# Two table gathers replaced by one-hot bf16 matmuls, with the per-tile vector work split into field halves and the PSUM tensors regrouped

A Trainium2 kernel in raw Bass, reviewed for correctness before it was run.

## The reference

~~~python
import numpy as np
import jax
import jax.numpy as jnp
def _softmax(x, axis=-1):
    return jax.nn.softmax(x, axis=axis)
def _gelu(x):
    return jax.nn.gelu(x, approximate=True)
def _silu(x):
    return jax.nn.silu(x)
def _sigmoid(x):
    return jax.nn.sigmoid(x)
def _layernorm(x, axis=-1, eps=1e-05):
    m = jnp.mean(x, axis=axis, keepdims=True)
    v = jnp.var(x, axis=axis, keepdims=True)
    return (x - m) / jnp.sqrt(v + eps)
def _scatter_add(tgt, idx, src, axis=0):
    return tgt.at[idx].add(src)
def _segment_sum(src, seg, n):
    return jax.ops.segment_sum(src, seg, n)
kernel_name = 'mk_dlrm_tower_d1_rec_r8_f7dd68'
def setup_inputs(seed: int=0):
    np.random.seed(seed)
    _w = jnp.asarray
    def _rec_inputs():
        import jax
        import jax.numpy as jnp
        _tk = jax.random.key(seed)
        dense_ctx = jax.random.normal(jax.random.fold_in(_tk, 190), (2048, 16), jnp.float32)
        ids = jnp.stack([jax.random.randint(jax.random.fold_in(_tk, 200 + f), (2048,), 0, v, jnp.int32) for f, v in enumerate([12500, 1000, 1250, 125000, 1250, 12500, 125000, 125000, 12500, 1000, 12500, 1000, 1000, 12500, 1000, 125000, 125000, 1000, 1250, 12500, 12500, 1000, 1000, 1250, 1250, 125000])], axis=1)
        tbl_0 = 0.05 * jax.random.normal(jax.random.fold_in(_tk, 500 + 0), (12500, 32), jnp.float32)
        tbl_1 = 0.05 * jax.random.normal(jax.random.fold_in(_tk, 500 + 1), (1000, 32), jnp.float32)
        tbl_2 = 0.05 * jax.random.normal(jax.random.fold_in(_tk, 500 + 2), (1250, 32), jnp.float32)
        tbl_3 = 0.05 * jax.random.normal(jax.random.fold_in(_tk, 500 + 3), (125000, 32), jnp.float32)
        tbl_4 = 0.05 * jax.random.normal(jax.random.fold_in(_tk, 500 + 4), (1250, 32), jnp.float32)
        tbl_5 = 0.05 * jax.random.normal(jax.random.fold_in(_tk, 500 + 5), (12500, 32), jnp.float32)
        tbl_6 = 0.05 * jax.random.normal(jax.random.fold_in(_tk, 500 + 6), (125000, 32), jnp.float32)
        tbl_7 = 0.05 * jax.random.normal(jax.random.fold_in(_tk, 500 + 7), (125000, 32), jnp.float32)
        tbl_8 = 0.05 * jax.random.normal(jax.random.fold_in(_tk, 500 + 8), (12500, 32), jnp.float32)
        tbl_9 = 0.05 * jax.random.normal(jax.random.fold_in(_tk, 500 + 9), (1000, 32), jnp.float32)
        tbl_10 = 0.05 * jax.random.normal(jax.random.fold_in(_tk, 500 + 10), (12500, 32), jnp.float32)
        tbl_11 = 0.05 * jax.random.normal(jax.random.fold_in(_tk, 500 + 11), (1000, 32), jnp.float32)
        tbl_12 = 0.05 * jax.random.normal(jax.random.fold_in(_tk, 500 + 12), (1000, 32), jnp.float32)
        tbl_13 = 0.05 * jax.random.normal(jax.random.fold_in(_tk, 500 + 13), (12500, 32), jnp.float32)
        tbl_14 = 0.05 * jax.random.normal(jax.random.fold_in(_tk, 500 + 14), (1000, 32), jnp.float32)
        tbl_15 = 0.05 * jax.random.normal(jax.random.fold_in(_tk, 500 + 15), (125000, 32), jnp.float32)
        tbl_16 = 0.05 * jax.random.normal(jax.random.fold_in(_tk, 500 + 16), (125000, 32), jnp.float32)
        tbl_17 = 0.05 * jax.random.normal(jax.random.fold_in(_tk, 500 + 17), (1000, 32), jnp.float32)
        tbl_18 = 0.05 * jax.random.normal(jax.random.fold_in(_tk, 500 + 18), (1250, 32), jnp.float32)
        tbl_19 = 0.05 * jax.random.normal(jax.random.fold_in(_tk, 500 + 19), (12500, 32), jnp.float32)
        tbl_20 = 0.05 * jax.random.normal(jax.random.fold_in(_tk, 500 + 20), (12500, 32), jnp.float32)
        tbl_21 = 0.05 * jax.random.normal(jax.random.fold_in(_tk, 500 + 21), (1000, 32), jnp.float32)
        tbl_22 = 0.05 * jax.random.normal(jax.random.fold_in(_tk, 500 + 22), (1000, 32), jnp.float32)
        tbl_23 = 0.05 * jax.random.normal(jax.random.fold_in(_tk, 500 + 23), (1250, 32), jnp.float32)
        tbl_24 = 0.05 * jax.random.normal(jax.random.fold_in(_tk, 500 + 24), (1250, 32), jnp.float32)
        tbl_25 = 0.05 * jax.random.normal(jax.random.fold_in(_tk, 500 + 25), (125000, 32), jnp.float32)
        _rk = jax.random.fold_in(_tk, 7)
        W_top1 = 0.0606339 * jax.random.normal(jax.random.fold_in(_tk, 801), (272, 512), jnp.float32)
        W_top2 = 0.0441942 * jax.random.normal(jax.random.fold_in(_tk, 802), (512, 256), jnp.float32)
        W_top3 = 0.0625 * jax.random.normal(jax.random.fold_in(_tk, 803), (256, 1), jnp.float32)
        b_top1 = jnp.zeros((512,), jnp.float32)
        b_top2 = jnp.zeros((256,), jnp.float32)
        return (dense_ctx, ids, tbl_0, tbl_1, tbl_2, tbl_3, tbl_4, tbl_5, tbl_6, tbl_7, tbl_8, tbl_9, tbl_10, tbl_11, tbl_12, tbl_13, tbl_14, tbl_15, tbl_16, tbl_17, tbl_18, tbl_19, tbl_20, tbl_21, tbl_22, tbl_23, tbl_24, tbl_25, W_top1, b_top1, W_top2, b_top2, W_top3)
    dense_ctx, ids, tbl_0, tbl_1, tbl_2, tbl_3, tbl_4, tbl_5, tbl_6, tbl_7, tbl_8, tbl_9, tbl_10, tbl_11, tbl_12, tbl_13, tbl_14, tbl_15, tbl_16, tbl_17, tbl_18, tbl_19, tbl_20, tbl_21, tbl_22, tbl_23, tbl_24, tbl_25, W_top1, b_top1, W_top2, b_top2, W_top3 = _rec_inputs()
    def _L0_rec_setup():
        import jax, jax.numpy as jnp
        import numpy as np
        M_FIELDS = 26
        H1 = 128
        H2 = 128
        BATCH = 256
        EMB_K = 32
        def _cin_layer(x_prev, x0, W, b):
            return jnp.einsum('bik,bjk,hij->bhk', x_prev, x0, W) + b[None, :, None]
        key = jax.random.key(seed)
        k0, k1, k2, k3, k4 = jax.random.split(key, 5)
        inputs = jax.random.normal(k0, (BATCH, M_FIELDS, EMB_K), dtype=jnp.float32)
        W1 = jax.random.normal(k1, (H1, M_FIELDS, M_FIELDS), dtype=jnp.float32) * 0.05
        b1 = jax.random.normal(k2, (H1,), dtype=jnp.float32) * 0.05
        W2 = jax.random.normal(k3, (H2, H1, M_FIELDS), dtype=jnp.float32) * 0.05
        b2 = jax.random.normal(k4, (H2,), dtype=jnp.float32) * 0.05
        return {'inputs': inputs, 'W1': W1, 'b1': b1, 'W2': W2, 'b2': b2}
    _L0_rec_all = _L0_rec_setup()
    _L0_rec_in = {k: v for k, v in _L0_rec_all.items() if k in ('W1', 'b1', 'W2', 'b2')}
    del _L0_rec_all
    return {'dense_ctx': dense_ctx, 'ids': ids, 'tbl_0': tbl_0, 'tbl_1': tbl_1, 'tbl_2': tbl_2, 'tbl_3': tbl_3, 'tbl_4': tbl_4, 'tbl_5': tbl_5, 'tbl_6': tbl_6, 'tbl_7': tbl_7, 'tbl_8': tbl_8, 'tbl_9': tbl_9, 'tbl_10': tbl_10, 'tbl_11': tbl_11, 'tbl_12': tbl_12, 'tbl_13': tbl_13, 'tbl_14': tbl_14, 'tbl_15': tbl_15, 'tbl_16': tbl_16, 'tbl_17': tbl_17, 'tbl_18': tbl_18, 'tbl_19': tbl_19, 'tbl_20': tbl_20, 'tbl_21': tbl_21, 'tbl_22': tbl_22, 'tbl_23': tbl_23, 'tbl_24': tbl_24, 'tbl_25': tbl_25, 'W_top1': W_top1, 'b_top1': b_top1, 'W_top2': W_top2, 'b_top2': b_top2, 'W_top3': W_top3, 'L0_rec_W1': _L0_rec_in['W1'], 'L0_rec_b1': _L0_rec_in['b1'], 'L0_rec_W2': _L0_rec_in['W2'], 'L0_rec_b2': _L0_rec_in['b2']}
def reference(dense_ctx, ids, tbl_0, tbl_1, tbl_2, tbl_3, tbl_4, tbl_5, tbl_6, tbl_7, tbl_8, tbl_9, tbl_10, tbl_11, tbl_12, tbl_13, tbl_14, tbl_15, tbl_16, tbl_17, tbl_18, tbl_19, tbl_20, tbl_21, tbl_22, tbl_23, tbl_24, tbl_25, W_top1, b_top1, W_top2, b_top2, W_top3, L0_rec_W1, L0_rec_b1, L0_rec_W2, L0_rec_b2):
    import jax
    import jax.numpy as jnp
    def _L0_rec_ref(inputs, W1, b1, W2, b2):
        import jax, jax.numpy as jnp
        import numpy as np
        M_FIELDS = 26
        H1 = 128
        H2 = 128
        BATCH = 256
        EMB_K = 32
        def _cin_layer(x_prev, x0, W, b):
            return jnp.einsum('bik,bjk,hij->bhk', x_prev, x0, W) + b[None, :, None]
        x1 = _cin_layer(inputs, inputs, W1, b1)
        x2 = _cin_layer(x1, inputs, W2, b2)
        res = jnp.concatenate([x1, x2], axis=1)
        return jnp.sum(res, axis=-1)
    e = jnp.stack([tbl_0[ids[:, 0]], tbl_1[ids[:, 1]], tbl_2[ids[:, 2]], tbl_3[ids[:, 3]], tbl_4[ids[:, 4]], tbl_5[ids[:, 5]], tbl_6[ids[:, 6]], tbl_7[ids[:, 7]], tbl_8[ids[:, 8]], tbl_9[ids[:, 9]], tbl_10[ids[:, 10]], tbl_11[ids[:, 11]], tbl_12[ids[:, 12]], tbl_13[ids[:, 13]], tbl_14[ids[:, 14]], tbl_15[ids[:, 15]], tbl_16[ids[:, 16]], tbl_17[ids[:, 17]], tbl_18[ids[:, 18]], tbl_19[ids[:, 19]], tbl_20[ids[:, 20]], tbl_21[ids[:, 21]], tbl_22[ids[:, 22]], tbl_23[ids[:, 23]], tbl_24[ids[:, 24]], tbl_25[ids[:, 25]]], axis=1)
    z = _L0_rec_ref(e, L0_rec_W1, L0_rec_b1, L0_rec_W2, L0_rec_b2)
    z = z.reshape(z.shape[0], -1)
    h = jnp.concatenate([z, dense_ctx], axis=1)
    h = jnp.maximum(h @ W_top1 + b_top1, 0.0)
    h = jnp.maximum(h @ W_top2 + b_top2, 0.0)
    y = h @ W_top3
    return y
_drawn_inputs = setup_inputs
def setup_inputs(seed=0):
    import zlib
    import numpy as np
    out = dict(_drawn_inputs(seed))
    spreads = {'b_top1': (0.0, 2.0), 'b_top2': (0.0, 0.8)}
    factors = {'tbl_0': 8.0,
     'tbl_1': 8.0,
     'tbl_2': 8.0,
     'tbl_3': 8.0,
     'tbl_4': 8.0,
     'tbl_5': 8.0,
     'tbl_6': 8.0,
     'tbl_7': 8.0,
     'tbl_8': 8.0,
     'tbl_9': 8.0,
     'tbl_10': 8.0,
     'tbl_11': 8.0,
     'tbl_12': 8.0,
     'tbl_13': 8.0,
     'tbl_14': 8.0,
     'tbl_15': 8.0,
     'tbl_16': 8.0,
     'tbl_17': 8.0,
     'tbl_18': 8.0,
     'tbl_19': 8.0,
     'tbl_20': 8.0,
     'tbl_21': 7.878,
     'tbl_22': 8.0,
     'tbl_23': 8.0,
     'tbl_24': 8.0,
     'tbl_25': 8.0,
     'L0_rec_W1': 8.0,
     'L0_rec_W2': 4.233,
     'dense_ctx': 6.251}
    for name, (base, spread) in spreads.items():
        noise = np.random.default_rng([zlib.crc32(name.encode()), seed]).standard_normal(out[name].shape)
        drawn = base * np.exp(spread * noise) if base else spread * noise
        out[name] = jnp.asarray(drawn.astype(out[name].dtype))
    for name, factor in factors.items():
        out[name] = (out[name] * factor).astype(out[name].dtype)
    return out
~~~

## The kernel before

This version passed the check below.

~~~python
import concourse.bass as bass
from concourse import mybir
from contextlib import ExitStack
FIELDS = 26
EMB = 32
HC = 128
P = 128
QUADS = P // EMB
SLOTS = 2
RING = 4
HALF = FIELDS // 2
B1, B2 = 7, HALF - 7
VARS = FIELDS + 1
ONE = HALF
VW0 = HALF + 1
def tri(n):
    return n * (n + 1) // 2
def tri_row(n, a):
    return a * n - a * (a - 1) // 2
U_T1 = 0
U_T2 = U_T1 + tri(B1)
U_11 = U_T2 + tri(B2)
U_X = U_11 + 1
U_1U = U_X + B1 * B2
U_ROWS = U_1U + HALF
W_T1 = 0
W_T2 = W_T1 + tri(B1)
W_X = W_T2 + tri(B2)
W_ROWS = W_X + B1 * B2
COL_W = U_ROWS
COL_X = COL_W + W_ROWS
COLS = COL_X + HALF * HALF
U_TO_U = 22
U_TO_W = U_X - U_TO_U
W_TO_W = P - W_ROWS - U_TO_W
W_TO_P = W_X - W_TO_W
P_PER = P // W_TO_P
P_TILES = -(-HALF // P_PER)
X_PER = P // HALF
X_TILES = -(-HALF // X_PER)
FIRST_U, FIRST_W, FIRST_P, FIRST_X, M_TILES = 0, 1 + HALF, 2 + 2 * HALF, 2 + 2 * HALF + P_TILES, \
    2 + 2 * HALF + P_TILES + X_TILES
def m_rows(m):
    if m < FIRST_W:
        return U_ROWS + (U_TO_U if m > FIRST_U else 0)
    if m < FIRST_P:
        return P if m < FIRST_P - 1 else W_ROWS
    if m < FIRST_X:
        return W_TO_P * min(P_PER, HALF - P_PER * (m - FIRST_P))
    return HALF * min(X_PER, HALF - X_PER * (m - FIRST_X))
PER_BANK = 512 // (VARS * QUADS)
BANKS = EMB // PER_BANK
FILLS = 2 * BANKS
def dlrm_tower(nc, dense_t, ids, tables, w_top1, b_top1, w_top2, b_top2, w_top3, w1, b1, w2, b2, y):
    fp32 = mybir.dt.float32
    i32 = mybir.dt.int32
    ALU = mybir.AluOpType
    ACT = mybir.ActivationFunctionType
    batch = dense_t.shape[1]
    n_dense = dense_t.shape[0]
    tiles = batch // P
    rows = P
    m1 = w_top1.shape[1] // P
    m2 = w_top2.shape[1] // P
    assert FILLS % RING == 0 and tiles % SLOTS == 0 and 2 * HC + n_dense == w_top1.shape[0]
    assert COLS <= 512 and m1 * rows <= 512 and m2 * rows <= 512
    ctx = ExitStack()
    with ctx:
        def sb(name, shape, dt=fp32):
            return ctx.enter_context(nc.sbuf_tensor(name, shape, dt))
        def ps(name, shape):
            return ctx.enter_context(nc.psum_tensor(name, shape, fp32))
        def sem(name):
            return ctx.enter_context(nc.semaphore(name))
        ids_all = sb("ids_all", [P, tiles, FIELDS], i32)
        idx = [sb(f"idx{s}", [P, FIELDS], i32) for s in range(SLOTS)]
        gath = [sb(f"gath{s}", [P, FIELDS, EMB]) for s in range(SLOTS)]
        emb_t = [sb(f"emb_t{s}", [P, EMB, VARS]) for s in range(SLOTS)]
        diag = [sb(f"diag{s}", [P, EMB, VARS, QUADS]) for s in range(SLOTS)]
        v_space = sb("v_space", [P, FIELDS * COLS])
        v = v_space[:, :].rearrange("p (j c) -> p j c", c=COLS)
        prod = [[sb("prod_u0", [P, EMB, U_ROWS])[:, :, :], sb("prod_w0", [P, EMB, W_ROWS])[:, :, :]],
                [sb("prod_u1", [P, EMB, U_ROWS])[:, :, :],
                 v_space[:, 0:EMB * W_ROWS].rearrange("p (c x) -> p c x", x=W_ROWS)]]
        mom = sb("mom", [P, M_TILES, rows])
        inner = [sb("inner_u", [U_X, HALF, rows]), sb("inner_w", [W_X, HALF, rows])]
        fold_w = sb("fold_w", [P, M_TILES, HC])
        w1_sb = sb("w1_sb", [P, FIELDS, FIELDS])
        w1_pairs = sb("w1_pairs", [P, COLS])
        w2_sb = sb("w2_sb", [P, FIELDS, HC])
        b2_sb = sb("b2_sb", [P, 1])
        b2_k = sb("b2_k", [P, 1])
        ident = sb("ident", [P, P])
        wt1 = sb("wt1", [P, 2, m1 * P])
        wt1_dense = sb("wt1_dense", [n_dense, m1 * P])
        wt2 = sb("wt2", [P, m1, m2 * P])
        wt3 = sb("wt3", [P, m2])
        bt1 = sb("bt1", [P, m1])
        bt2 = sb("bt2", [P, m2])
        dense_sb = sb("dense_sb", [n_dense, rows])
        z_sb = sb("z_sb", [P, 2, rows])
        h1_sb = sb("h1_sb", [P, m1, rows])
        h2_sb = sb("h2_sb", [P, m2, rows])
        y_sb = sb("y_sb", [1, rows])
        bank = [ps(f"bank{i}", [P, 512]) for i in range(RING)]
        z_ps = ps("z_ps", [P, 2, rows])
        h1_ps = ps("h1_ps", [P, m1, rows])
        h2_ps = ps("h2_ps", [P, m2, rows])
        y_ps = ps("y_ps", [1, rows])
        ids_loaded = sem("ids_loaded")
        w1_loaded = sem("w1_loaded")
        w2_loaded = sem("w2_loaded")
        mlp_loaded = sem("mlp_loaded")
        dense_loaded = sem("dense_loaded")
        consts_set = sem("consts_set")
        ident_zeroed = sem("ident_zeroed")
        ident_set = sem("ident_set")
        w1_diag_set = sem("w1_diag_set")
        w1_summed = sem("w1_summed")
        v_filled = sem("v_filled")
        v_copied = sem("v_copied")
        v_added = sem("v_added")
        v_joined = sem("v_joined")
        wt_filled = sem("wt_filled")
        wt_copied = sem("wt_copied")
        b2_scaled = sem("b2_scaled")
        idx_staged = sem("idx_staged")
        tile_begun = sem("tile_begun")
        gathered = [sem(f"gathered{s}") for s in range(SLOTS)]
        transposed = sem("transposed")
        diag_ready = sem("diag_ready")
        prod_ready = [sem("prod_u_ready"), sem("prod_w_ready")]
        bank_filled = sem("bank_filled")
        bank_emptied = sem("bank_emptied")
        u_moved = sem("u_moved")
        w_moved = sem("w_moved")
        p_moved = sem("p_moved")
        x_moved = sem("x_moved")
        z_filled = sem("z_filled")
        z_copied = sem("z_copied")
        h1_filled = sem("h1_filled")
        h1_ready = sem("h1_ready")
        h2_filled = sem("h2_filled")
        h2_ready = sem("h2_ready")
        y_filled = sem("y_filled")
        y_copied = sem("y_copied")
        y_stored = sem("y_stored")
        W1_LOADS, MLP_LOADS = 2, 6
        CONSTS = 3 * SLOTS
        PARTS = 2
        joined_u = v[:, HALF:, COL_X:COL_X + U_ROWS + U_TO_U]
        joined_w = v[:, 0:HALF, COL_X:COL_X + P]
        joined_p = v[:, 0:P_TILES, 0:P_PER * W_TO_P]
        sources = [w1_pairs[:, 0:U_ROWS]] + [joined_u[:, w, :] for w in range(HALF)] \
            + [joined_w[:, u, :] for u in range(HALF)] + [w1_pairs[:, COL_W:COL_X]] \
            + [joined_p[:, p, 0:m_rows(FIRST_P + p)] for p in range(P_TILES)] \
            + [w1_pairs[:, COL_X + X_PER * HALF * x:COL_X + X_PER * HALF * x + m_rows(FIRST_X + x)]
               for x in range(X_TILES)]
        lots = []
        for m, source in enumerate(sources):
            if lots and lots[-1][0] == m_rows(m) and len(lots[-1][2]) < 4:
                lots[-1][2].append(source)
            else:
                lots.append((m_rows(m), m, [source]))
        TRIANGLES = ((U_T1, B1, 0), (U_T2, B2, B1), (COL_W + W_T1, B1, HALF), (COL_W + W_T2, B2, HALF + B1))
        block = ctx.enter_context(nc.Block())
        @block.sync
        def _(sp):
            sp.dma_start(ids_all[:, :, :], ids).then_inc(ids_loaded, 16)
            sp.dma_start(w1_sb[:, :, :], w1).then_inc(w1_loaded, 16)
            sp.dma_start(w1_pairs[:, U_11:U_11 + 1], b1).then_inc(w1_loaded, 16)
            sp.dma_start(w2_sb[:, :, :], w2).then_inc(w2_loaded, 16)
            sp.dma_start(b2_sb[:, :], b2).then_inc(w2_loaded, 16)
            sp.dma_start(wt1[:, :, :], w_top1[0:2 * HC, :].rearrange("(k p) m -> p k m", p=P)).then_inc(mlp_loaded, 16)
            sp.dma_start(wt1_dense[:, :], w_top1[2 * HC:2 * HC + n_dense, :]).then_inc(mlp_loaded, 16)
            sp.dma_start(wt2[:, :, :], w_top2.rearrange("(k p) m -> p k m", p=P)).then_inc(mlp_loaded, 16)
            sp.dma_start(wt3[:, :], w_top3).then_inc(mlp_loaded, 16)
            sp.dma_start(bt1[:, :], b_top1).then_inc(mlp_loaded, 16)
            sp.dma_start(bt2[:, :], b_top2).then_inc(mlp_loaded, 16)
            def load_dense(t):
                sp.dma_start(dense_sb[:, :], dense_t[:, bass.ds(t * rows, rows)]).then_inc(dense_loaded, 16)
            def store_y(t):
                sp.wait_ge(y_copied, t + 1)
                sp.dma_start(y[:, bass.ds(t * rows, rows)], y_sb[:, :]).then_inc(y_stored, 16)
            def move(tile, lane, src, signal):
                sp.dma_start(mom[lane:lane + src.shape[0], tile, :], src).then_inc(signal, 16)
            def move_u(t):
                sp.wait_ge(bank_emptied, PARTS * (FILLS * t + BANKS))
                move(slice(FIRST_U + 1, FIRST_W), U_ROWS, inner[0][0:U_TO_U, :, :], u_moved)
                move(slice(FIRST_W, FIRST_P - 1), W_ROWS, inner[0][U_TO_U:U_X, :, :], w_moved)
                for k in range(X_PER):
                    n = len(range(k, HALF, X_PER))
                    move(slice(FIRST_X, FIRST_X + n), k * HALF,
                         mom[U_1U:U_ROWS, FIRST_U + 1 + k:FIRST_W:X_PER, :], x_moved)
            def move_w(t):
                sp.wait_ge(bank_emptied, PARTS * FILLS * (t + 1))
                move(slice(FIRST_W, FIRST_P - 1), W_ROWS + U_TO_W, inner[1][0:W_TO_W, :, :], w_moved)
                for k in range(P_PER):
                    n = len(range(k, HALF, P_PER))
                    move(slice(FIRST_P, FIRST_P + n), k * W_TO_P, inner[1][W_TO_W:W_X, k::P_PER, :], p_moved)
            load_dense(0)
            move_u(0)
            move_w(0)
            with sp.Fori(1, tiles) as t:
                sp.wait_ge(h1_filled, t)
                load_dense(t)
                move_u(t)
                move_w(t)
                store_y(t - 1)
            store_y(tiles - 1)
            sp.wait_ge(y_stored, 16 * tiles)
        @block.gpsimd
        def _(pool):
            def gather(t, s, free):
                if free is not None:
                    pool.wait_ge(transposed, free)
                nc.gpsimd.tensor_copy(idx[s][:, :], ids_all[:, t, :]).then_inc(idx_staged, 1)
                pool.wait_ge(idx_staged, t + 1)
                pool.sem_inc(tile_begun, 1)
                for f in range(FIELDS):
                    nc.gpsimd.indirect_dma_start(
                        gath[s][:, f, :], None, tables[f],
                        bass.IndirectOffsetOnAxis(idx[s][:, f:f + 1], 0)).then_inc(gathered[s], 16)
            nc.gpsimd.memset(ident[:, :], 0.0).then_inc(ident_zeroed, 1)
            pool.wait_ge(ident_zeroed, 1)
            nc.gpsimd.affine_select(out=ident[:, :], in_=ident[:, :], compare_op=ALU.not_equal, fill=1.0, base=0,
                                    pattern=[[-1, P]], channel_multiplier=1).then_inc(ident_set, 1)
            pool.wait_ge(ids_loaded, 16)
            for s in range(SLOTS):
                gather(s, s, None)
            with pool.Fori(1, tiles // SLOTS) as n:
                for s in range(SLOTS):
                    gather(SLOTS * n + s, s, 2 * (SLOTS * (n - 1) + s + 1))
        @block.scalar
        def _(act):
            act.wait_ge(w1_loaded, 16 * W1_LOADS)
            for first, size, field in TRIANGLES:
                for a in range(size):
                    col = first + tri_row(size, a)
                    last = nc.scalar.copy(w1_pairs[:, col:col + 1], w1_sb[:, field + a, field + a:field + a + 1])
            last.then_inc(w1_diag_set, 1)
            act.wait_ge(w2_loaded, 32)
            nc.scalar.mul(b2_k[:, :], b2_sb[:, :], float(EMB)).then_inc(b2_scaled, 1)
            for j in range(FIELDS):
                act.wait_ge(v_filled, j + 1)
                nc.scalar.copy(v[:, j, :], bank[j % RING][:, 0:COLS]).then_inc(v_copied, 1)
            def copy_fold_w():
                for k, (size, at, sources) in enumerate(lots):
                    act.wait_ge(wt_filled, k + 1)
                    nc.scalar.copy(fold_w[0:size, at:at + len(sources), :],
                                   bank[k % RING][0:size, 0:len(sources) * HC].rearrange(
                                       "p (j h) -> p j h", h=HC)).then_inc(wt_copied, 1)
            act.wait_ge(mlp_loaded, 16 * MLP_LOADS)
            act.wait_ge(b2_scaled, 1)
            def empty_banks(t, i):
                for k in range(BANKS):
                    fill = BANKS * i + k
                    act.wait_ge(bank_filled, FILLS * t + fill + 1)
                    at = k * PER_BANK * QUADS
                    src = bank[fill % RING][:, 0:PER_BANK * VARS * QUADS].rearrange(
                        "p (g j r) -> p j g r", j=VARS, r=QUADS)
                    size, first, own, same = [(U_ROWS, FIRST_U, slice(ONE, VARS), slice(0, ONE)),
                                              (W_ROWS, FIRST_W, slice(0, ONE + 1), slice(VW0, VARS))][i]
                    dst = mom[0:size, first:first + HALF + 1, at:at + PER_BANK * QUADS]
                    nc.scalar.copy(dst.rearrange("p j (g r) -> p j g r", r=QUADS),
                                   src[0:size, own]).then_inc(bank_emptied, 1)
                    size = [U_X, W_X][i]
                    dst = inner[i][0:size, :, at:at + PER_BANK * QUADS]
                    nc.scalar.copy(dst.rearrange("p j (g r) -> p j g r", r=QUADS),
                                   src[0:size, same]).then_inc(bank_emptied, 1)
            def relu_h1(t):
                act.wait_ge(h1_filled, t + 1)
                for m in range(m1):
                    last = nc.scalar.activation(h1_sb[:, m, :], h1_ps[:, m, :], ACT.Relu, bias=bt1[:, m:m + 1])
                last.then_inc(h1_ready, 1)
            def relu_h2(t):
                act.wait_ge(h2_filled, t + 1)
                for m in range(m2):
                    last = nc.scalar.activation(h2_sb[:, m, :], h2_ps[:, m, :], ACT.Relu, bias=bt2[:, m:m + 1])
                last.then_inc(h2_ready, 1)
            def copy_y(t, stored):
                act.wait_ge(y_filled, t + 1)
                if stored is not None:
                    act.wait_ge(y_stored, stored)
                nc.scalar.copy(y_sb[:, :], y_ps[:, :]).then_inc(y_copied, 1)
            def copy_z(t):
                act.wait_ge(z_filled, t + 1)
                nc.scalar.copy(z_sb[:, 0, :], z_ps[:, 0, :])
                nc.scalar.activation(z_sb[:, 1, :], z_ps[:, 1, :], ACT.Identity, bias=b2_k[:, :]).then_inc(z_copied, 1)
            for i in range(2):
                empty_banks(0, i)
            copy_fold_w()
            copy_z(0)
            def tile(t, stored):
                act.wait_ge(z_filled, t)
                empty_banks(t, 0)
                relu_h1(t - 1)
                empty_banks(t, 1)
                relu_h2(t - 1)
                copy_y(t - 1, stored)
                copy_z(t)
            tile(1, None)
            with act.Fori(2, tiles) as t:
                tile(t, 16 * (t - 1))
            relu_h1(tiles - 1)
            relu_h2(tiles - 1)
            copy_y(tiles - 1, 16 * (tiles - 1))
        @block.vector
        def _(dve):
            for s in range(SLOTS):
                nc.vector.memset(emb_t[s][:, :, ONE:VW0], 1.0).then_inc(consts_set, 1)
                nc.vector.memset(diag[s][:, :, :, :], 0.0).then_inc(consts_set, 1)
                nc.vector.memset(prod[s][0][:, :, U_11:U_X], 1.0).then_inc(consts_set, 1)
            nc.vector.memset(w1_pairs[:, U_1U:U_ROWS], 0.0)
            dve.wait_ge(w1_loaded, 16 * W1_LOADS)
            for first, pf in ((U_X, 0), (COL_W + W_X, HALF)):
                qf = pf + B1
                nc.vector.tensor_tensor(
                    w1_pairs[:, first:first + B1 * B2].rearrange("p (a b) -> p a b", b=B2),
                    w1_sb[:, pf:qf, qf:qf + B2],
                    w1_sb[:, qf:qf + B2, pf:qf].rearrange("p b a -> p a b"), ALU.add)
            nc.vector.tensor_tensor(
                w1_pairs[:, COL_X:].rearrange("p (w u) -> p w u", u=HALF), w1_sb[:, HALF:, 0:HALF],
                w1_sb[:, 0:HALF, HALF:].rearrange("p u w -> p w u"), ALU.add)
            for first, size, field in TRIANGLES:
                for a in range(size - 1):
                    col = first + tri_row(size, a) + 1
                    f = field + a
                    last = nc.vector.tensor_tensor(
                        w1_pairs[:, col:col + size - 1 - a], w1_sb[:, f, f + 1:field + size],
                        w1_sb[:, f + 1:field + size, f], ALU.add)
            last.then_inc(w1_summed, 1)
            def fold():
                cross = v[:, :, COL_X:].rearrange("p j (w u) -> p j w u", u=HALF)
                x_u = v[:, :, U_X:U_1U].rearrange("p j (a b) -> p j a b", b=B2)
                x_w = v[:, :, COL_W + W_X:COL_X].rearrange("p j (a b) -> p j a b", b=B2)
                first, second = [], []
                for t1, t2, f, x, across in ((U_T1, U_T2, 0, x_u, cross),
                                             (COL_W + W_T1, COL_W + W_T2, HALF, x_w,
                                              cross.rearrange("p j w u -> p j u w"))):
                    g = HALF - f
                    others = slice(g, g + HALF)
                    for t, n, lo in ((t1, B1, 0), (t2, B2, B1)):
                        for a in range(n):
                            at = t + tri_row(n, a)
                            first.append((v[:, others, at:at + n - a], across[:, f + lo + a, :, lo + a:lo + n]))
                            if a + 1 < n:
                                second.append((v[:, others, at + 1:at + n - a],
                                               across[:, f + lo + a + 1:f + lo + n, :, lo + a].rearrange(
                                                   "p b o -> p o b")))
                    first.append((x[:, others, :, :], across[:, f + B1:f + HALF, :, 0:B1].rearrange(
                        "p b o a -> p o a b")))
                    second.append((x[:, others, :, :], across[:, f:f + B1, :, B1:HALF].rearrange(
                        "p a o b -> p o a b")))
                    for a in range(B1):
                        at = t1 + tri_row(B1, a)
                        outer = slice(f + B1, f + HALF)
                        first.append((v[:, outer, at:at + B1 - a],
                                      x[:, f + a:f + B1, a, :].rearrange("p m b -> p b m")))
                        if a + 1 < B1:
                            second.append((v[:, outer, at + 1:at + B1 - a],
                                           x[:, f + a, a + 1:, :].rearrange("p m b -> p b m")))
                    for b in range(B2):
                        at = t2 + tri_row(B2, b)
                        outer = slice(f, f + B1)
                        first.append((v[:, outer, at:at + B2 - b],
                                      x[:, f + B1 + b:f + HALF, :, b].rearrange("p m a -> p a m")))
                        if b + 1 < B2:
                            second.append((v[:, outer, at + 1:at + B2 - b], x[:, f + B1 + b, :, b + 1:]))
                dve.wait_ge(v_copied, FIELDS)
                for kept, left in first:
                    last = nc.vector.tensor_tensor(kept, kept, left, ALU.add)
                last.then_inc(v_added, 1)
                dve.wait_ge(v_added, 1)
                for kept, left in second:
                    last = nc.vector.tensor_tensor(kept, kept, left, ALU.add)
                last.then_inc(v_added, 1)
                dve.wait_ge(v_added, 2)
                v_u, v_w = v[:, 0:HALF, :], v[:, HALF:, :]
                nc.vector.tensor_copy(joined_u[:, :, 0:U_ROWS], v_w[:, :, 0:U_ROWS])
                nc.vector.tensor_copy(joined_u[:, :, U_ROWS:], v_u[:, :, 0:U_TO_U])
                nc.vector.tensor_copy(joined_w[:, :, 0:W_ROWS], v_u[:, :, COL_W:COL_X])
                nc.vector.tensor_copy(joined_w[:, :, W_ROWS:W_ROWS + U_TO_W], v_u[:, :, U_TO_U:U_X])
                nc.vector.tensor_copy(joined_w[:, :, W_ROWS + U_TO_W:],
                                      v_w[:, :, COL_W:COL_W + W_TO_W]).then_inc(v_joined, 1)
                dve.wait_ge(v_joined, 1)
                for k in range(P_PER):
                    n = len(range(k, HALF, P_PER))
                    last = nc.vector.tensor_copy(joined_p[:, 0:n, k * W_TO_P:(k + 1) * W_TO_P],
                                                 v_w[:, k::P_PER, COL_W + W_TO_W:COL_W + W_X])
                last.then_inc(v_joined, 1)
            def tile_in(t, s, turn, free):
                dve.wait_ge(gathered[s], 16 * FIELDS * (turn + 1))
                for field, at in ((0, 0), (HALF, VW0)):
                    nc.vector.transpose(emb_t[s][:, :, at:at + HALF].rearrange("p c j -> p j c"),
                                        gath[s][:, field:field + HALF, :]).then_inc(transposed, 1)
                dve.wait_ge(transposed, 2 * (t + 1))
                if free is not None:
                    dve.wait_ge(bank_filled, free)
                for r in range(QUADS):
                    q = slice(EMB * r, EMB * (r + 1))
                    nc.vector.tensor_copy(diag[s][q, :, :, r], emb_t[s][q, :, :]).then_inc(diag_ready, 1)
            def products(s, i, t1, t2, x, at):
                e = emb_t[s]
                out = prod[s][i]
                for t, n, lo in ((t1, B1, at), (t2, B2, at + B1)):
                    for a in range(n):
                        col = t + tri_row(n, a)
                        nc.vector.tensor_tensor(
                            out[:, :, col:col + n - a], e[:, :, lo + a:lo + a + 1].broadcast_to([P, EMB, n - a]),
                            e[:, :, lo + a:lo + n], ALU.mult)
                last = nc.vector.tensor_tensor(
                    out[:, :, x:x + B1 * B2].rearrange("p c (a b) -> p c a b", b=B2),
                    e[:, :, at:at + B1].unsqueeze(3).broadcast_to([P, EMB, B1, B2]),
                    e[:, :, at + B1:at + HALF].unsqueeze(2).broadcast_to([P, EMB, B1, B2]), ALU.mult)
                if i == 0:
                    last = nc.vector.tensor_copy(out[:, :, U_1U:U_ROWS], e[:, :, 0:HALF])
                last.then_inc(prod_ready[i], 1)
            def products_u(s):
                products(s, 0, U_T1, U_T2, U_X, 0)
            def products_w(s):
                products(s, 1, W_T1, W_T2, W_X, VW0)
            dve.wait_ge(consts_set, CONSTS)
            tile_in(0, 0, 0, None)
            products_u(0)
            products_w(0)
            fold()
            tile_in(1, 1, 0, None)
            products_u(1)
            dve.wait_ge(wt_filled, len(lots))
            products_w(1)
            with dve.Fori(1, tiles // SLOTS) as n:
                for s in range(SLOTS):
                    tile_in(SLOTS * n + s, s, n, FILLS * (SLOTS * (n - 1) + s + 1))
                    products_u(s)
                    products_w(s)
        @block.tensor
        def _(pe):
            pe.wait_ge(w2_loaded, 32)
            pe.wait_ge(w1_diag_set, 1)
            pe.wait_ge(w1_summed, 1)
            for j in range(FIELDS):
                if j >= RING:
                    pe.wait_ge(v_copied, j - RING + 1)
                nc.tensor.matmul(bank[j % RING][:, 0:COLS], w2_sb[:, j, :], w1_pairs[:, :],
                                 start=True, stop=True).then_inc(v_filled, 1)
            def transpose_fold_w():
                pe.wait_ge(v_joined, 2)
                pe.wait_ge(ident_set, 1)
                pe.wait_ge(bank_emptied, PARTS * FILLS)
                for k, (size, _, sources) in enumerate(lots):
                    if k >= RING:
                        pe.wait_ge(wt_copied, k - RING + 1)
                    for g, src in enumerate(sources):
                        last = nc.tensor.transpose(bank[k % RING][0:size, g * HC:(g + 1) * HC], src, ident[:, :])
                    last.then_inc(wt_filled, 1)
                pe.wait_ge(wt_copied, len(lots))
            def moments(t, s, i):
                first = isinstance(t, int) and t == 0
                size = W_ROWS if i else U_ROWS
                if i == 0:
                    pe.wait_ge(diag_ready, QUADS * (t + 1))
                pe.wait_ge(prod_ready[i], t + 1)
                for k in range(BANKS):
                    fill = BANKS * i + k
                    if not (first and fill < RING):
                        pe.wait_ge(bank_emptied, PARTS * (FILLS * t + fill - RING + 1))
                    for g in range(PER_BANK):
                        at = g * VARS * QUADS
                        last = nc.tensor.matmul(bank[fill % RING][0:size, at:at + VARS * QUADS],
                                                prod[s][i][:, k * PER_BANK + g, :],
                                                diag[s][:, k * PER_BANK + g, :, :], start=True, stop=True)
                    last.then_inc(bank_filled, 1)
            cubic_u = list(range(FIRST_U + 1, FIRST_W))
            cubic_w = list(range(FIRST_W, FIRST_P - 1))
            cubic_p = list(range(FIRST_P, FIRST_X))
            quadratic = [FIRST_U, FIRST_P - 1] + list(range(FIRST_X, M_TILES))
            def contract(z, tiles_of_z, part):
                for m in part:
                    last = nc.tensor.matmul(z_ps[:, z, :], fold_w[0:m_rows(m), m, :], mom[0:m_rows(m), m, :],
                                            start=(m == tiles_of_z[0]), stop=(m == tiles_of_z[-1]))
                return last
            def contract_u(t):
                pe.wait_ge(bank_emptied, PARTS * (FILLS * t + BANKS))
                pe.wait_ge(u_moved, 16 * (t + 1))
                contract(1, cubic_u + cubic_w + cubic_p, cubic_u)
            def contract_rest(t):
                pe.wait_ge(bank_emptied, PARTS * FILLS * (t + 1))
                pe.wait_ge(w_moved, 32 * (t + 1))
                contract(1, cubic_u + cubic_w + cubic_p, cubic_w)
                pe.wait_ge(p_moved, 16 * P_PER * (t + 1))
                contract(1, cubic_u + cubic_w + cubic_p, cubic_p)
                pe.wait_ge(x_moved, 16 * X_PER * (t + 1))
                contract(0, quadratic, quadratic).then_inc(z_filled, 1)
            def layer1(t):
                pe.wait_ge(z_copied, t + 1)
                pe.wait_ge(dense_loaded, 16 * (t + 1))
                for m in range(m1):
                    cols = slice(m * P, (m + 1) * P)
                    for k in range(2):
                        nc.tensor.matmul(h1_ps[:, m, :], wt1[:, k, cols], z_sb[:, k, :], start=(k == 0), stop=False)
                    last = nc.tensor.matmul(h1_ps[:, m, :], wt1_dense[:, cols], dense_sb[:, :], start=False, stop=True)
                last.then_inc(h1_filled, 1)
            def layer2(t):
                pe.wait_ge(h1_ready, t + 1)
                for m in range(m2):
                    for k in range(m1):
                        last = nc.tensor.matmul(h2_ps[:, m, :], wt2[:, k, m * P:(m + 1) * P], h1_sb[:, k, :],
                                                start=(k == 0), stop=(k == m1 - 1))
                last.then_inc(h2_filled, 1)
            def layer3(t):
                pe.wait_ge(h2_ready, t + 1)
                if not (isinstance(t, int) and t == 0):
                    pe.wait_ge(y_copied, t)
                for k in range(m2):
                    last = nc.tensor.matmul(y_ps[:, :], wt3[:, k:k + 1], h2_sb[:, k, :],
                                            start=(k == 0), stop=(k == m2 - 1))
                last.then_inc(y_filled, 1)
            pe.wait_ge(v_copied, FIELDS)
            for i in range(2):
                moments(0, 0, i)
            transpose_fold_w()
            contract_u(0)
            contract_rest(0)
            pe.wait_ge(mlp_loaded, 16 * MLP_LOADS)
            def tile(t, s):
                moments(t, s, 0)
                layer1(t - 1)
                moments(t, s, 1)
                layer2(t - 1)
                contract_u(t)
                layer3(t - 1)
                contract_rest(t)
            tile(1, 1)
            with pe.Fori(1, tiles // SLOTS) as n:
                for s in range(SLOTS):
                    tile(SLOTS * n + s, s)
            layer1(tiles - 1)
            layer2(tiles - 1)
            layer3(tiles - 1)
def kernel(**inputs):
    import numpy as np
    import concourse.bacc as bacc
    from concourse.bass_utils import run_bass_kernel_spmd
    nc = bacc.Bacc("TRN2", target_bir_lowering=False, num_devices=1)
    a = {k: np.asarray(x) for k, x in inputs.items()}
    batch = a["ids"].shape[0]
    ids = a["ids"].reshape(batch // P, EMB, QUADS, FIELDS).transpose(2, 1, 0, 3).reshape(P, batch // P, FIELDS)
    arrays = {"dense_t": a["dense_ctx"].T, "ids": ids}
    for f in range(FIELDS):
        arrays[f"tbl_{f}"] = a[f"tbl_{f}"]
    arrays["w_top1"] = a["W_top1"]
    arrays["b_top1"] = a["b_top1"].reshape(-1, P).T
    arrays["w_top2"] = a["W_top2"]
    arrays["b_top2"] = a["b_top2"].reshape(-1, P).T
    arrays["w_top3"] = a["W_top3"].reshape(-1, P).T
    arrays["w1"] = a["L0_rec_W1"]
    arrays["b1"] = a["L0_rec_b1"].reshape(HC, 1)
    arrays["w2"] = a["L0_rec_W2"].transpose(1, 2, 0)
    arrays["b2"] = a["L0_rec_b2"].reshape(HC, 1)
    arrays = {f"in_{k}": np.ascontiguousarray(x) for k, x in arrays.items()}
    ap = {k[3:]: nc.dram_tensor(k, x.shape, mybir.dt.from_np(x.dtype), kind="ExternalInput").ap()
          for k, x in arrays.items()}
    y = nc.dram_tensor("y", (1, batch), mybir.dt.float32, kind="ExternalOutput").ap()
    dlrm_tower(nc, ap["dense_t"], ap["ids"], [ap[f"tbl_{f}"] for f in range(FIELDS)], ap["w_top1"], ap["b_top1"],
               ap["w_top2"], ap["b_top2"], ap["w_top3"], ap["w1"], ap["b1"], ap["w2"], ap["b2"], y)
    r = run_bass_kernel_spmd(nc, [arrays], core_ids=[0])
    return r.results[0]["y"].reshape(batch, 1)
~~~

## The change

The kernel should issue two fewer indirect gathers per tile. Tables 21 and 22, with 1000 rows each, stay on chip as three bf16 cuts whose sum restores the fp32 rows, and a one-hot mask built by `is_equal` multiplies them on TensorE. The lookup for tile t+1 runs one tile ahead. The vector work of a tile is split so that the first 13 fields are transposed, spread and multiplied while the other gathers are still landing. `h2_ps` and `y_ps` now share a tensor, which leaves a PSUM bank for `look_ps`.

~~~diff
--- before.py
+++ after.py
@@ -12,8 +12,10 @@
 B1, B2 = 7, HALF - 7
 VARS = FIELDS + 1
 ONE = HALF
 VW0 = HALF + 1
+LOOK0, LOOKS = 21, 2
+CUTS = 3
 def tri(n):
     return n * (n + 1) // 2
 def tri_row(n, a):
     return a * n - a * (a - 1) // 2
@@ -50,10 +52,11 @@
     return HALF * min(X_PER, HALF - X_PER * (m - FIRST_X))
 PER_BANK = 512 // (VARS * QUADS)
 BANKS = EMB // PER_BANK
 FILLS = 2 * BANKS
-def dlrm_tower(nc, dense_t, ids, tables, w_top1, b_top1, w_top2, b_top2, w_top3, w1, b1, w2, b2, y):
+def dlrm_tower(nc, dense_t, ids, look_ids, look_tables, tables, w_top1, b_top1, w_top2, b_top2, w_top3, w1, b1, w2, b2, y):
     fp32 = mybir.dt.float32
+    bf16 = mybir.dt.bfloat16
     i32 = mybir.dt.int32
     ALU = mybir.AluOpType
     ACT = mybir.ActivationFunctionType
     batch = dense_t.shape[1]
@@ -61,9 +64,12 @@
     tiles = batch // P
     rows = P
     m1 = w_top1.shape[1] // P
     m2 = w_top2.shape[1] // P
+    look_per = -(-look_tables.shape[1] // P)
+    look_parts = look_tables.shape[1] // look_per
     assert FILLS % RING == 0 and tiles % SLOTS == 0 and 2 * HC + n_dense == w_top1.shape[0]
+    assert look_per * look_parts == look_tables.shape[1] and HALF <= LOOK0 <= FIELDS - LOOKS
     assert COLS <= 512 and m1 * rows <= 512 and m2 * rows <= 512
     ctx = ExitStack()
     with ctx:
         def sb(name, shape, dt=fp32):
@@ -74,8 +80,13 @@
             return ctx.enter_context(nc.semaphore(name))
         ids_all = sb("ids_all", [P, tiles, FIELDS], i32)
         idx = [sb(f"idx{s}", [P, FIELDS], i32) for s in range(SLOTS)]
         gath = [sb(f"gath{s}", [P, FIELDS, EMB]) for s in range(SLOTS)]
+        look_ids_sb = sb("look_ids_sb", [P, LOOKS, rows], i32)
+        look_rows = sb("look_rows", [P, look_per], i32)
+        look_rest = sb("look_rest", [P, LOOKS, look_per, EMB])
+        look_cuts = sb("look_cuts", [P, LOOKS, look_per, CUTS, EMB], bf16)
+        hits = sb("hits", [P, LOOKS, look_per, rows], bf16)
         emb_t = [sb(f"emb_t{s}", [P, EMB, VARS]) for s in range(SLOTS)]
         diag = [sb(f"diag{s}", [P, EMB, VARS, QUADS]) for s in range(SLOTS)]
         v_space = sb("v_space", [P, FIELDS * COLS])
         v = v_space[:, :].rearrange("p (j c) -> p j c", c=COLS)
@@ -104,15 +115,18 @@
         y_sb = sb("y_sb", [1, rows])
         bank = [ps(f"bank{i}", [P, 512]) for i in range(RING)]
         z_ps = ps("z_ps", [P, 2, rows])
         h1_ps = ps("h1_ps", [P, m1, rows])
-        h2_ps = ps("h2_ps", [P, m2, rows])
-        y_ps = ps("y_ps", [1, rows])
+        h2_y_ps = ps("h2_y_ps", [P, m2 + 1, rows])
+        h2_ps, y_ps = h2_y_ps[:, 0:m2, :], h2_y_ps[0:1, m2, :]
+        look_ps = ps("look_ps", [P, LOOKS, CUTS, EMB])
         ids_loaded = sem("ids_loaded")
         w1_loaded = sem("w1_loaded")
         w2_loaded = sem("w2_loaded")
         mlp_loaded = sem("mlp_loaded")
         dense_loaded = sem("dense_loaded")
+        look_table_loaded = sem("look_table_loaded")
+        look_ids_loaded = sem("look_ids_loaded")
         consts_set = sem("consts_set")
         ident_zeroed = sem("ident_zeroed")
         ident_set = sem("ident_set")
         w1_diag_set = sem("w1_diag_set")
@@ -123,11 +137,18 @@
         v_joined = sem("v_joined")
         wt_filled = sem("wt_filled")
         wt_copied = sem("wt_copied")
         b2_scaled = sem("b2_scaled")
+        look_rows_set = sem("look_rows_set")
+        cut_made = sem("cut_made")
+        rest_made = sem("rest_made")
         idx_staged = sem("idx_staged")
         tile_begun = sem("tile_begun")
-        gathered = [sem(f"gathered{s}") for s in range(SLOTS)]
+        gathered_u = [sem(f"gathered_u{s}") for s in range(SLOTS)]
+        gathered_w = [sem(f"gathered_w{s}") for s in range(SLOTS)]
+        hits_ready = sem("hits_ready")
+        looked_up = sem("looked_up")
+        look_copied = sem("look_copied")
         transposed = sem("transposed")
         diag_ready = sem("diag_ready")
         prod_ready = [sem("prod_u_ready"), sem("prod_w_ready")]
         bank_filled = sem("bank_filled")
@@ -170,8 +191,15 @@
             sp.dma_start(w1_sb[:, :, :], w1).then_inc(w1_loaded, 16)
             sp.dma_start(w1_pairs[:, U_11:U_11 + 1], b1).then_inc(w1_loaded, 16)
             sp.dma_start(w2_sb[:, :, :], w2).then_inc(w2_loaded, 16)
             sp.dma_start(b2_sb[:, :], b2).then_inc(w2_loaded, 16)
+            sp.dma_start(look_rest[0:look_parts, :, :, :],
+                         look_tables.rearrange("f (p i) k -> p f i k", i=look_per)).then_inc(look_table_loaded, 16)
+            def load_look_ids(t):
+                sp.dma_start(look_ids_sb[:, :, :],
+                             look_ids[bass.ds(t, 1), :, :].broadcast_to([P, LOOKS, rows])).then_inc(
+                                 look_ids_loaded, 16)
+            load_look_ids(0)
             sp.dma_start(wt1[:, :, :], w_top1[0:2 * HC, :].rearrange("(k p) m -> p k m", p=P)).then_inc(mlp_loaded, 16)
             sp.dma_start(wt1_dense[:, :], w_top1[2 * HC:2 * HC + n_dense, :]).then_inc(mlp_loaded, 16)
             sp.dma_start(wt2[:, :, :], w_top2.rearrange("(k p) m -> p k m", p=P)).then_inc(mlp_loaded, 16)
             sp.dma_start(wt3[:, :], w_top3).then_inc(mlp_loaded, 16)
@@ -197,17 +225,28 @@
                 move(slice(FIRST_W, FIRST_P - 1), W_ROWS + U_TO_W, inner[1][0:W_TO_W, :, :], w_moved)
                 for k in range(P_PER):
                     n = len(range(k, HALF, P_PER))
                     move(slice(FIRST_P, FIRST_P + n), k * W_TO_P, inner[1][W_TO_W:W_X, k::P_PER, :], p_moved)
-            load_dense(0)
-            move_u(0)
-            move_w(0)
-            with sp.Fori(1, tiles) as t:
+            def next_look_ids(t):
+                sp.wait_ge(hits_ready, t)
+                load_look_ids(t)
+            def tile(t):
                 sp.wait_ge(h1_filled, t)
                 load_dense(t)
+                if not (isinstance(t, int) and t + 2 >= tiles):
+                    next_look_ids(t + 2)
                 move_u(t)
                 move_w(t)
                 store_y(t - 1)
+            load_dense(0)
+            next_look_ids(1)
+            next_look_ids(2)
+            move_u(0)
+            move_w(0)
+            with sp.Fori(1, tiles - 2) as t:
+                tile(t)
+            tile(tiles - 2)
+            tile(tiles - 1)
             store_y(tiles - 1)
             sp.wait_ge(y_stored, 16 * tiles)
         @block.gpsimd
         def _(pool):
@@ -216,12 +255,18 @@
                     pool.wait_ge(transposed, free)
                 nc.gpsimd.tensor_copy(idx[s][:, :], ids_all[:, t, :]).then_inc(idx_staged, 1)
                 pool.wait_ge(idx_staged, t + 1)
                 pool.sem_inc(tile_begun, 1)
-                for f in range(FIELDS):
+                for f in range(HALF):
                     nc.gpsimd.indirect_dma_start(
                         gath[s][:, f, :], None, tables[f],
-                        bass.IndirectOffsetOnAxis(idx[s][:, f:f + 1], 0)).then_inc(gathered[s], 16)
+                        bass.IndirectOffsetOnAxis(idx[s][:, f:f + 1], 0)).then_inc(gathered_u[s], 16)
+                for f in [*range(HALF, LOOK0), *range(LOOK0 + LOOKS, FIELDS)]:
+                    nc.gpsimd.indirect_dma_start(
+                        gath[s][:, f, :], None, tables[f],
+                        bass.IndirectOffsetOnAxis(idx[s][:, f:f + 1], 0)).then_inc(gathered_w[s], 16)
+            nc.gpsimd.iota(look_rows[:, :], pattern=[[1, look_per]], base=0,
+                           channel_multiplier=look_per).then_inc(look_rows_set, 1)
             nc.gpsimd.memset(ident[:, :], 0.0).then_inc(ident_zeroed, 1)
             pool.wait_ge(ident_zeroed, 1)
             nc.gpsimd.affine_select(out=ident[:, :], in_=ident[:, :], compare_op=ALU.not_equal, fill=1.0, base=0,
                                     pattern=[[-1, P]], channel_multiplier=1).then_inc(ident_set, 1)
@@ -388,19 +433,53 @@
                     n = len(range(k, HALF, P_PER))
                     last = nc.vector.tensor_copy(joined_p[:, 0:n, k * W_TO_P:(k + 1) * W_TO_P],
                                                  v_w[:, k::P_PER, COL_W + W_TO_W:COL_W + W_X])
                 last.then_inc(v_joined, 1)
+            def cut_look_tables():
+                dve.wait_ge(look_table_loaded, 16)
+                rest = look_rest[0:look_parts, :, :, :]
+                for cut in range(CUTS):
+                    if cut:
+                        dve.wait_ge(rest_made, cut)
+                    part = look_cuts[0:look_parts, :, :, cut, :]
+                    nc.vector.tensor_copy(part, rest).then_inc(cut_made, 1)
+                    if cut + 1 < CUTS:
+                        dve.wait_ge(cut_made, cut + 1)
+                        nc.vector.tensor_tensor(rest, rest, part, ALU.subtract).then_inc(rest_made, 1)
+            def find(t):
+                dve.wait_ge(look_ids_loaded, 16 * (t + 1))
+                shape = [look_parts, LOOKS, look_per, rows]
+                nc.vector.tensor_tensor(
+                    hits[0:look_parts, :, :, :],
+                    look_ids_sb[0:look_parts, :, :].unsqueeze(2).broadcast_to(shape),
+                    look_rows[0:look_parts, :].unsqueeze(1).unsqueeze(3).broadcast_to(shape),
+                    ALU.is_equal).then_inc(hits_ready, 1)
             def tile_in(t, s, turn, free):
-                dve.wait_ge(gathered[s], 16 * FIELDS * (turn + 1))
-                for field, at in ((0, 0), (HALF, VW0)):
+                dve.wait_ge(looked_up, t + 1)
+                nc.vector.tensor_reduce(gath[s][:, LOOK0:LOOK0 + LOOKS, :],
+                                        look_ps[:, :, :, :].rearrange("p f c k -> p f k c"),
+                                        mybir.AxisListType.X, ALU.add).then_inc(look_copied, 1)
+                if not (isinstance(t, int) and t + 1 == tiles):
+                    find(t + 1)
+                for half, gathered, field, at in ((0, gathered_u, 0, 0), (1, gathered_w, HALF, VW0)):
+                    dve.wait_ge(gathered[s], 16 * (HALF - half * LOOKS) * (turn + 1))
+                    if half:
+                        dve.wait_ge(look_copied, t + 1)
                     nc.vector.transpose(emb_t[s][:, :, at:at + HALF].rearrange("p c j -> p j c"),
                                         gath[s][:, field:field + HALF, :]).then_inc(transposed, 1)
-                dve.wait_ge(transposed, 2 * (t + 1))
-                if free is not None:
-                    dve.wait_ge(bank_filled, free)
-                for r in range(QUADS):
-                    q = slice(EMB * r, EMB * (r + 1))
-                    nc.vector.tensor_copy(diag[s][q, :, :, r], emb_t[s][q, :, :]).then_inc(diag_ready, 1)
+                    dve.wait_ge(transposed, 2 * t + half + 1)
+                    if free is not None and half == 0:
+                        dve.wait_ge(bank_filled, free)
+                    places = slice(at, at + HALF) if half else slice(at, ONE + 1)
+                    for r in range(QUADS):
+                        q = slice(EMB * r, EMB * (r + 1))
+                        nc.vector.tensor_copy(diag[s][q, :, places, r], emb_t[s][q, :, places]).then_inc(
+                            diag_ready, 1)
+                    if half == 0:
+                        products_u(s)
+                if isinstance(t, int) and t == 1:
+                    dve.wait_ge(wt_filled, len(lots))
+                products_w(s)
             def products(s, i, t1, t2, x, at):
                 e = emb_t[s]
                 out = prod[s][i]
                 for t, n, lo in ((t1, B1, at), (t2, B2, at + B1)):
@@ -420,21 +499,19 @@
                 products(s, 0, U_T1, U_T2, U_X, 0)
             def products_w(s):
                 products(s, 1, W_T1, W_T2, W_X, VW0)
             dve.wait_ge(consts_set, CONSTS)
+            cut_look_tables()
+            dve.wait_ge(look_rows_set, 1)
+            find(0)
             tile_in(0, 0, 0, None)
-            products_u(0)
-            products_w(0)
             fold()
             tile_in(1, 1, 0, None)
-            products_u(1)
-            dve.wait_ge(wt_filled, len(lots))
-            products_w(1)
-            with dve.Fori(1, tiles // SLOTS) as n:
+            with dve.Fori(1, tiles // SLOTS - 1) as n:
                 for s in range(SLOTS):
                     tile_in(SLOTS * n + s, s, n, FILLS * (SLOTS * (n - 1) + s + 1))
-                    products_u(s)
-                    products_w(s)
+            for s in range(SLOTS):
+                tile_in(tiles - SLOTS + s, s, tiles // SLOTS - 1, FILLS * (tiles - 2 * SLOTS + s + 1))
         @block.tensor
         def _(pe):
             pe.wait_ge(w2_loaded, 32)
             pe.wait_ge(w1_diag_set, 1)
@@ -454,13 +531,25 @@
                     for g, src in enumerate(sources):
                         last = nc.tensor.transpose(bank[k % RING][0:size, g * HC:(g + 1) * HC], src, ident[:, :])
                     last.then_inc(wt_filled, 1)
                 pe.wait_ge(wt_copied, len(lots))
+            def look_up(t):
+                pe.wait_ge(hits_ready, t + 1)
+                if isinstance(t, int) and t == 0:
+                    pe.wait_ge(cut_made, CUTS)
+                else:
+                    pe.wait_ge(look_copied, t)
+                for f in range(LOOKS):
+                    for i in range(look_per):
+                        last = nc.tensor.matmul(look_ps[:, f, :, :], hits[0:look_parts, f, i, :],
+                                                look_cuts[0:look_parts, f, i, :, :],
+                                                start=(i == 0), stop=(i == look_per - 1))
+                last.then_inc(looked_up, 1)
             def moments(t, s, i):
                 first = isinstance(t, int) and t == 0
                 size = W_ROWS if i else U_ROWS
                 if i == 0:
-                    pe.wait_ge(diag_ready, QUADS * (t + 1))
+                    pe.wait_ge(diag_ready, 2 * QUADS * (t + 1))
                 pe.wait_ge(prod_ready[i], t + 1)
                 for k in range(BANKS):
                     fill = BANKS * i + k
                     if not (first and fill < RING):
@@ -502,40 +591,46 @@
                     last = nc.tensor.matmul(h1_ps[:, m, :], wt1_dense[:, cols], dense_sb[:, :], start=False, stop=True)
                 last.then_inc(h1_filled, 1)
             def layer2(t):
                 pe.wait_ge(h1_ready, t + 1)
+                if not (isinstance(t, int) and t == 0):
+                    pe.wait_ge(y_copied, t)
                 for m in range(m2):
                     for k in range(m1):
                         last = nc.tensor.matmul(h2_ps[:, m, :], wt2[:, k, m * P:(m + 1) * P], h1_sb[:, k, :],
                                                 start=(k == 0), stop=(k == m1 - 1))
                 last.then_inc(h2_filled, 1)
             def layer3(t):
                 pe.wait_ge(h2_ready, t + 1)
-                if not (isinstance(t, int) and t == 0):
-                    pe.wait_ge(y_copied, t)
                 for k in range(m2):
                     last = nc.tensor.matmul(y_ps[:, :], wt3[:, k:k + 1], h2_sb[:, k, :],
                                             start=(k == 0), stop=(k == m2 - 1))
                 last.then_inc(y_filled, 1)
+            look_up(0)
+            look_up(1)
             pe.wait_ge(v_copied, FIELDS)
             for i in range(2):
                 moments(0, 0, i)
             transpose_fold_w()
             contract_u(0)
             contract_rest(0)
             pe.wait_ge(mlp_loaded, 16 * MLP_LOADS)
             def tile(t, s):
+                if not (isinstance(t, int) and t + 1 == tiles):
+                    look_up(t + 1)
                 moments(t, s, 0)
                 layer1(t - 1)
                 moments(t, s, 1)
                 layer2(t - 1)
                 contract_u(t)
                 layer3(t - 1)
                 contract_rest(t)
             tile(1, 1)
-            with pe.Fori(1, tiles // SLOTS) as n:
+            with pe.Fori(1, tiles // SLOTS - 1) as n:
                 for s in range(SLOTS):
                     tile(SLOTS * n + s, s)
+            for s in range(SLOTS):
+                tile(tiles - SLOTS + s, s)
             layer1(tiles - 1)
             layer2(tiles - 1)
             layer3(tiles - 1)
 def kernel(**inputs):
@@ -545,10 +640,12 @@
     nc = bacc.Bacc("TRN2", target_bir_lowering=False, num_devices=1)
     a = {k: np.asarray(x) for k, x in inputs.items()}
     batch = a["ids"].shape[0]
     ids = a["ids"].reshape(batch // P, EMB, QUADS, FIELDS).transpose(2, 1, 0, 3).reshape(P, batch // P, FIELDS)
-    arrays = {"dense_t": a["dense_ctx"].T, "ids": ids}
-    for f in range(FIELDS):
+    look = slice(LOOK0, LOOK0 + LOOKS)
+    arrays = {"dense_t": a["dense_ctx"].T, "ids": ids, "look_ids": ids[:, :, look].transpose(1, 2, 0),
+              "look_tables": np.stack([a[f"tbl_{f}"] for f in range(FIELDS)[look]])}
+    for f in [*range(LOOK0), *range(LOOK0 + LOOKS, FIELDS)]:
         arrays[f"tbl_{f}"] = a[f"tbl_{f}"]
     arrays["w_top1"] = a["W_top1"]
     arrays["b_top1"] = a["b_top1"].reshape(-1, P).T
     arrays["w_top2"] = a["W_top2"]
@@ -561,8 +658,8 @@
     arrays = {f"in_{k}": np.ascontiguousarray(x) for k, x in arrays.items()}
     ap = {k[3:]: nc.dram_tensor(k, x.shape, mybir.dt.from_np(x.dtype), kind="ExternalInput").ap()
           for k, x in arrays.items()}
     y = nc.dram_tensor("y", (1, batch), mybir.dt.float32, kind="ExternalOutput").ap()
-    dlrm_tower(nc, ap["dense_t"], ap["ids"], [ap[f"tbl_{f}"] for f in range(FIELDS)], ap["w_top1"], ap["b_top1"],
+    dlrm_tower(nc, ap["dense_t"], ap["ids"], ap["look_ids"], ap["look_tables"], [ap.get(f"tbl_{f}") for f in range(FIELDS)], ap["w_top1"], ap["b_top1"],
                ap["w_top2"], ap["b_top2"], ap["w_top3"], ap["w1"], ap["b1"], ap["w2"], ap["b2"], y)
     r = run_bass_kernel_spmd(nc, [arrays], core_ids=[0])
     return r.results[0]["y"].reshape(batch, 1)
~~~

## The check

The check is the build for the chip, then a run in the instruction-level simulator with its race detector on. The run must end, and the outputs must be finite and agree with the reference within bounds. The ways it can end:

A. it passes
B. a data race: two accesses to the same memory (SBUF, PSUM or DRAM) that nothing orders, a PSUM bank conflict among them
C. a semaphore race: a wait that different increments can meet, or an increment or clear that is not ordered with a wait and can change what the wait sees
D. deadlock or hang: instructions wait on each other for ever, whether the build finds the cycle, the simulator stops, or the run times out
E. NaN or inf turns up in an output or on the way
F. wrong values: finite, but they differ from the reference by more than the check allows
G. a read of memory that was never written or still holds another tile's data, or an access out of bounds
H. the build refuses the kernel: no space, an operand or instruction that the hardware rules do not allow, or a check of the builder such as low-precision accumulation
I. the chip stops the program with an error

## The review, before the run

**Lookup ring.**
- `hits`: `find(t+1)` writes it after `dve.wait_ge(looked_up, t + 1)`, so `look_up(t)` has finished reading. TensorE reads it after `hits_ready >= t + 1`.
- `look_ps`: `look_up(t)` waits `look_copied >= t`, so the reduce of tile t-1 is done. The reduce waits `looked_up >= t + 1`.
- `look_ids_sb`: load t waits `hits_ready >= t`, so `find(t-1)` is finished. That find had itself waited for load t-1. Only one load is ever in flight on `look_ids_loaded`, so 16(t+1) has one meaning.
- Trips: SP loads 0, 1 and 2 up front, then t+2 for t = 1..13, which gives loads 0..15. Finds run 0..15, since the one in tile 15 is skipped. Lookups run 0, 1, then t+1 for t = 1..14.

**Deadlock.** `look_up(1)` needs `find(1)`, which needs load 1, which needs `find(0)`. None of these depends on the SP moves. `next_look_ids(2)` precedes `move_u(0)` but needs only `find(1)`, inside `tile_in(0)`. In steady state SP has passed `h1_filled >= t`, so `moments(t, s, 0)` has run. That needed all of tile t's `diag`, which VectorE writes after `find(t+1)`. The wait for `hits_ready >= t + 2` is therefore already met.

**Split gathers and halves.**
- `gathered_u` takes 13 DMAs per turn. `gathered_w` takes 8 + 3 = 11, matching `HALF - half * LOOKS`.
- Fields 21 and 22 of `gath` come from the reduce, and the second transpose waits `look_copied`.
- `transposed` still reaches 2(t+1) per tile, so the pool's wait before it reuses `idx` and `gath` still holds.
- `diag_ready` is now 8 per tile and TensorE waits `2 * QUADS * (t + 1)`. Columns 0..13 and 14..26 cover all 27.
- The `bank_filled` wait in half 0 precedes every write to `diag` and `prod`. Its peeled values, 16·13 and 16·14, equal 16(t-1). `products_w(1)`, which overlays `v_space`, still follows `wt_filled`.

**PSUM.** Four ring banks, `z_ps`, `h1_ps`, `h2_y_ps` (1536 B) and `look_ps` (768 B) need eight banks at one tensor per bank. `layer3` writes y after `h2_ready`. The `y_copied` wait moved into `layer2`, so h2 is not written while ScalarE reads y. The Trainium skill's PSUM page says a starting matmul clears written-bits over the whole bank in the quadrants it writes, but not the data. Both shared banks hold only groups that run one after another, so no partial sum is lost.

**Shapes and values.** 1000 = 125 × 8. Iota gives 8p + i, matching `(p i)`. Only partitions 0..124 of `hits` and `look_cuts` are written and read. Mask columns use the same p order as `ids`, so matmul output rows match the gathered rows. Ids below 1000 compare exactly: the skill's VectorE page says integer operands are converted to fp32 and are exact below 2^24. Three 8-bit significands rebuild a 24-bit fp32 value. The waits on `cut_made` and `rest_made` order the in-place subtraction.

**SBUF space, the tight spot.** The declared tensors total 212,388 bytes per partition; the old ones took 202,116. The skill's SBUF page leaves about 208 KiB, or 212,992 bytes, after the descriptor scratch. Padding every tensor to 32 bytes gives about 212,608 and to 64 bytes about 212,864. It fits, with a few hundred bytes or less to spare.

**Builder forms.** The 3-free-dimension broadcasts in `tensor_tensor` resemble those already in `products`. The table load is four-dimensional, but its last two dimensions merge. Among the new forms are the positional `tensor_reduce` arguments, int32 inputs with a bf16 result, and a dynamic DRAM slice broadcast over partitions. None looks against a rule, and the reduce writes fp32.

The place that deserves least trust is the SBUF margin, followed by these new call forms. No ordering or count is left open.

Chances: A 81%, B 4%, C 2%, D 2%, E 1%, F 2%, G 1%, H 6%, I 1%.

Forecast: A

## The result

The version passed the check.

## Why

The one run shown of the changed kernel is a pass, so these explanations rest on the code. No version with a part left out is shown, and each slip below is not run.

**One lookup ahead.**
- `find(t + 1)` follows `dve.wait_ge(looked_up, t + 1)` in `tile_in`, so `hits` is rewritten only after `look_up(t)` has read it.
- `look_up(t)` waits `look_copied >= t`, so `look_ps` is refilled only after the reduce of tile t-1.
- With `find(t + 1)` above the `looked_up` wait, VectorE could overwrite the mask under TensorE.

**Ids buffer and loop ends.**
- `next_look_ids(t)` waits `hits_ready >= t`. `find(t-1)` has then finished, and that find itself waited for load t-1. One load is in flight at a time.
- With 16 tiles, SP issues loads 0, 1 and 2, then t+2 for t = 1..13, which makes 0..15.
- VectorE and TensorE loop n = 1..6 (tiles 2..13) and peel tiles 14 and 15, so the test `t + 1 == tiles` sees a Python integer. Without the peel, tile 15 would run `find(16)` and wait for a seventeenth load that is never issued.

**Counts of the split tile.**
- `gathered_u` gets 13 × 16 = 208 per turn. `gathered_w` gets 11 × 16 = 176, and `HALF - half * LOOKS` asks for exactly that. Asking for 208 would stop VectorE at the first turn, and the pool's next gather into that slot would wait for a second transpose that never comes.
- `diag_ready` rises by 8 per tile and TensorE waits `2 * QUADS * (t + 1)`. With the old factor, `moments(t, s, 0)` would wait for no more of VectorE's work on tile t than the first half and `products_u`. It could then read `diag` places 14..26 before the second half wrote them.
- Fields 21 and 22 of `gath` come from the reduce, and `dve.wait_ge(look_copied, t + 1)` stands before the second transpose.

**Shared PSUM banks.**
- In `look_up`, loop `f` is outside loop `i`, so field 0's eight matmuls end before field 1's `start` clears the written-bits of the bank. With the loops swapped, field 0's second matmul would overwrite instead of add. Field 0 would lose every row whose id matched at i = 0.
- `h2_ps` and `y_ps` now share a bank. `layer3` writes after `h2_ready`, and `layer2` now waits `y_copied >= t`, so ScalarE is not reading y while TensorE writes h2. Left in `layer3`, that wait would leave the pair resting on ScalarE's queue order through `h1_ready`, since `copy_y(t-1)` precedes `relu_h1(t)` there. Whether the race detector accepts that alone is not run.

**Values.**
- 1000 = 125 × 8. Iota gives 8p + i, the same split as `(p i)`, and of `hits` and `look_cuts` only partitions 0..124 are used.
- Each id matches one row, so the PSUM sum is that row's cut plus zeros.
- The three cuts carry 8 bits of significand each, and `rest_made` and `cut_made` order each subtraction against its copy. One cut fewer would leave about 16 bits. Whether the check would still accept that is not run.

**Space.** The declared tensors total 212,388 bytes per partition. The pass shows that the build placed them. It does not show the builder's limit or padding, nor does it settle whether two fewer gathers save time.

## On a chip

No run on a chip and no timing is shown, so speed is open, and so is whether TensorE, VectorE and ScalarE keep apart on the shared PSUM banks under real timing. From the code, every hand-over on `look_ps` and `h2_y_ps` has a semaphore on the producing instruction, and `look_ids_loaded` never has two loads in flight, so these hand-overs do not lean on simulator timing alone.

## The review in hindsight

The forecast was right. What decided it was counting both ends of the rings: loads 0..15, finds 0..15, lookups 0, 1, then t+1 for t = 1..14. It then matched the split counts, 13 and 11 gathers and 8 `diag_ready` per tile, to the new waits. The deadlock paragraph followed the chain from `h1_filled` back to `hits_ready >= t + 2` instead of trusting that loading ahead is safe.

The sum of the declared tensors was worth doing, because the change adds 10,272 bytes to a nearly full partition. It put the main remaining doubt on the build, where by its estimate a few hundred bytes or less were left.

One place was thinner than the rest. The new call forms were closed with "None looks against a rule", without going through each one. For the positional `tensor_reduce` arguments, the int32 comparison into bf16 and the dynamic DRAM slice spread over partitions, it is the pass that settles the question.

## What to carry to other kernels

When one per-tile step is split in two, recount every semaphore the step raises and change each wait with it, including waits on other engines. When a value is prepared one trip ahead, count loads, writes and reads over the whole run and check that the last trips ask for nothing that is never produced. When two PSUM results are moved into one bank, finish one accumulation group before the next starts, and check that each writer of that bank waits for the readers of both results. When buffers are added to a nearly full SBUF, sum the bytes per partition.
